# A change to a kernel

A Trainium2 kernel in raw Bass. Each change is traced through the code before it is run; then its result is given, and at the end why.

## The inputs

From the reference program:

~~~python
kernel_name = 'mk_lm_tower_d1_tok_ids256_r4_f9e41c'
~~~

The reference program's inputs, by name, type and shape:

~~~text
x: int32 [16, 128]
fside_BS_continuous_positions: float32 [16, 128]
L0_tok_emb: float32 [64, 64]
L0_tok_locality_shapes: float32 [64, 4]
L0_tok_w1: float32 [128, 64, 7]
L0_tok_b1: float32 [128]
L0_tok_w2: float32 [64, 128, 5]
L0_tok_b2: float32 [64]
L0_tok_w3: float32 [1, 64, 3]
L0_tok_b3: float32 [1]
L0_tok_multiscale_widths: float32 [4]
L0_tok_scale_weights: float32 [4]
L0_attn_log_lambda_real: float32 [64]
L0_attn_lambda_imag: float32 [64]
L0_attn_log_dt: float32 [64]
L0_attn_B: float32 [64, 64]
L0_attn_C_real: float32 [64, 64]
L0_attn_C_imag: float32 [64, 64]
L0_ffn_W1: float32 [64, 256]
L0_ffn_b1: float32 [256]
L0_ffn_Wg: float32 [256, 8]
L0_ffn_bg: float32 [8]
L0_ffn_Wd: float32 [8, 256, 64]
L0_ffn_bd: float32 [8, 64]
~~~

## The kernel

This version passes the check below. Parts that the changes do not touch are left out, as marked.

~~~python
from contextlib import ExitStack
import concourse.bass as bass
import numpy as np
from concourse import mybir
ALU = mybir.AluOpType
ACT = mybir.ActivationFunctionType
F32 = mybir.dt.float32
BF16 = mybir.dt.bfloat16
F32R = mybir.dt.float32r
I32 = mybir.dt.int32
P = 128
NB = 16
G = 4
GB = NB // G
T = GB * P
D = 64
V = 64
NL = 4
NS = 4
C1 = 128
K1, K2, K3 = 7, 5, 3
HID = 256
KH = HID // P
NE = 8
PADX = P + 6
PADH = P + 4
TURN = 2.0 ** 26
TURN_MASK = 0x3FFFFFC
PI_BELOW = 3.1415925
EPS = 1e-5
ROUND = 1.5 * 2.0 ** 23
def columns(*parts):
    at, out = 0, {}
    for name, width in parts:
        out[name] = slice(at, at + width)
        at += width
    return out, at
SMALL, NSMALL = columns(
# ... lines 39 to 41 left out
STATE, NSTATE = columns(("B", 2 * P), ("C_re", D), ("C_im", D), ("W1", HID), ("Wg", KH * NE))
def repeat(ap, axis, n):
    ap = ap.unsqueeze(axis)
    shape = list(ap.shape)
    shape[axis] = n
    return ap.broadcast_to(shape)
def tower(nc, x, positions, small, w1, w2, state, wd, bd, out):
    ctx = ExitStack()
    with ctx:
        def sb(name, shape, dt=F32):
            return ctx.enter_context(nc.sbuf_tensor(name, shape, dt))
        def sem(name):
            return ctx.enter_context(nc.semaphore(name))
        pair = [ctx.enter_context(nc.psum_tensor(f"pair{i}", [P, 2, T], F32)) for i in range(2)]
        bank = [pair[i // 2][:, i % 2, :] for i in range(4)]
        bank += [ctx.enter_context(nc.psum_tensor(f"bank{i}", [P, T], F32))[:, :] for i in range(4, 6)]
        state_bank, layer_bank = bank[4], bank[5]
        hid_pair = ctx.enter_context(nc.psum_tensor("hid_pair", [P, 2, T], F32))
# ... lines 60 to 62 left out
        sm = sb("sm", [P, NSMALL])
# ... lines 64 to 70 left out
        def col(name):
            return sm[:, SMALL[name]]
        identity = sm[:, SMALL["shift"].start + 1:SMALL["shift"].start + 1 + P]
        def shift(k):
            return sm[:, SMALL["shift"].start + k:SMALL["shift"].start + k + P]
# ... lines 76 to 100 left out
        picked = sb("picked", [P, G, GB, D])
        wave = sb("wave", [P, G, NS * T])
        angle = sb("angle", [P, G, NS * T], I32)
        bell = sb("bell", [P, G, NS * T])
        bdr = [bell[0:96, G - 1, k * NE * D:(k + 1) * NE * D] for k in (1, 2)]
        basis = sb("basis", [P, G, T])
        neg_pi = sb("neg_pi", [P, 1])
# ... lines 108 to 121 left out
        W = GB * D
        def spent_rows(k):
            return spent[:, :, k * W:(k + 1) * W].rearrange("p g (b d) -> p g b d", b=GB)
        normed = [spent_rows(0), spent_rows(1)]
        xT, x2T = (spent[:, :, k * W:(k + 1) * W].rearrange("p g (b t) -> p g b t", b=2) for k in (2, 3))
        scaled, result = spent_rows(4), spent_rows(5)
        H = bell[:, :, 0:KH * T].rearrange("p g (k t) -> p g k t", k=KH)
        neg_C_im = sb("neg_C_im", [P, D])
        spar = sb("spar", [P, 32])
        powers = sb("powers", [P, 2, P + 1])
        ptmp = sb("ptmp", [P, 4, P])
        drive_tab = sb("drive_tab", [P, P])
        turn_tab = sb("turn_tab", [P, 2, P])
        decay = sb("decay", [P, GB, P])
        logits = sb("logits", [P, G, GB, NE])
        top = sb("top", [P, G, GB])
        below = sb("below", [P, G, GB, NE])
        chosen = sb("chosen", [P, G, GB, NE], I32)
        expl = sb("expl", [P, G, GB, NE])
        denom = sb("denom", [P, G, GB])
        prob = sb("prob", [P, G, GB])
        with ExitStack() as early:
            def early_sb(name, shape, dt=F32):
                return early.enter_context(nc.sbuf_tensor(name, shape, dt))
            onehot = early_sb("onehot", [P, NB, PADX], F32R)
            onehot_b = early_sb("onehot_b", [V, NB, P], BF16)
            w1p = [early_sb(f"w1p{i}", [P, 4, C1], F32R) for i in range(2)]
            h1 = early_sb("h1", [P, NB, PADH])
            h2 = early_sb("h2", [P, G // 2, GB, P])
        wd_high, wd_low = (sb(f"wd_{n}", [P, KH, NE * D], F32R) for n in ("high", "low"))
        H_high, H_low = (sb(f"H_{n}", [P, 2, KH, T], F32R) for n in ("high", "low"))
        ld = {n: sem(f"ld_{n}") for n in ("x", "pos", "small", "w1", "w2", "state", "wd", "bd")}
        stored = sem("stored")
        dve_chain, pool_chain = sem("dve_chain"), sem("pool_chain")
        s_pad = sem("s_pad")
        s_cst = sem("s_cst")
        s_emb_split = sem("s_emb_split")
        s_onehot = sem("s_onehot")
        s_w1_part = sem("s_w1_part")
        s_bd_part, s_bd_left = sem("s_bd_part"), sem("s_bd_left")
        s_dist, s_picked0 = sem("s_dist"), sem("s_picked0")
        s_copied = [sem("s_copied0"), sem("s_copied1")]
        s_bd_split = sem("s_bd_split")
        s_shapes_mm, s_shapes, s_emb_mm = sem("s_shapes_mm"), sem("s_shapes"), sem("s_emb_mm")
        s_conv1, s_h1 = sem("s_conv1"), sem("s_h1")
        s_conv2, s_h2 = sem("s_conv2"), sem("s_h2")
        s_taps_mm, s_taps = sem("s_taps_mm"), sem("s_taps")
        s_ctx_mm, s_ctx = sem("s_ctx_mm"), sem("s_ctx")
        s_amp_exp, s_negb3 = sem("s_amp_exp"), sem("s_negb3")
        s_gain, s_amps = sem("s_gain"), sem("s_amps")
        s_phase, s_ampden = sem("s_phase"), sem("s_ampden")
        s_z, s_z_pool, s_angle = sem("s_z"), sem("s_z_pool"), sem("s_angle")
        s_square, s_square_pool, s_bell, s_cos = sem("s_square"), sem("s_square_pool"), sem("s_bell"), sem("s_cos")
        s_prod, s_basis, s_basis_pool = sem("s_prod"), sem("s_basis"), sem("s_basis_pool")
        s_sexp, s_spar_neg = sem("s_sexp"), sem("s_spar_neg")
        s_neg_C = sem("s_neg_C")
        s_tables = sem("s_tables")
        s_field, s_ha = sem("s_field"), sem("s_ha")
        s_mv = [sem("s_mv0"), sem("s_mv1")]
        s_rstd = [sem("s_rstd0"), sem("s_rstd1")]
        s_normed = [sem("s_normed0"), sem("s_normed1")]
        s_turn = [sem("s_turn0"), sem("s_turn1")]
        s_xT = [sem("s_xT0"), sem("s_xT1")]
        s_v, s_drive = sem("s_v"), sem("s_drive")
        s_turned = sem("s_turned")
        s_y, s_hb = sem("s_y"), sem("s_hb")
        s_wd_split, s_H_split = sem("s_wd_split"), sem("s_H_split")
        s_hid, s_H = sem("s_hid"), sem("s_H")
        s_logit, s_lread, s_below = sem("s_logit"), sem("s_lread"), sem("s_below")
        s_expl, s_prob = sem("s_expl"), sem("s_prob")
        s_exp_mm = [sem("s_exp_mm0"), sem("s_exp_mm1")]
        s_last_mm, s_last_copied = sem("s_last_mm"), sem("s_last_copied")
        s_result, s_last = sem("s_result"), sem("s_last")
        scale_pairs = [slice(k * T, (k + 2) * T) for k in range(0, NS, 2)]
        def widths_away(engine, g):
            return engine.tensor_tensor(
                wave[:, g, :].rearrange("p (s t) -> p s t", s=NS),
                repeat(dist[:, g * GB:(g + 1) * GB, :].rearrange("p b t -> p (b t)"), 1, NS),
                repeat(inv_width[:, g, :, :].rearrange("p s b -> p (s b)"), 2, P), ALU.mult)
        def z_is_there(engine, g):
            if g < G - 1:
                engine.wait_ge(s_z, g + 1)
            else:
                engine.wait_ge(s_z_pool, 1)
        block = ctx.enter_context(nc.Block())
        @block.sync
        def _(sp):
            sp.dma_start(sm[:, :], small).then_inc(ld["small"], 16)
            for half in range(2):
                rows = slice(half * V, half * V + V)
                sp.dma_start(bytes_pad[rows, :, 3 - half:3 - half + P], repeat(x, 0, V)).then_inc(ld["x"], 16)
            sp.dma_start(posb[:, :, :], repeat(positions, 0, P)).then_inc(ld["pos"], 16)
            sp.dma_start(w2_sb[:, :, :], w2).then_inc(ld["w2"], 16)
            sp.dma_start(st_sb[:, :], state).then_inc(ld["state"], 16)
            sp.dma_start(wd_sb[:, :, :], wd).then_inc(ld["wd"], 16)
            for g in range(G):
                if g < G - 1:
                    sp.wait_ge(s_result, g + 1)
                else:
                    sp.wait_ge(s_last, GB)
                sp.dma_start(out[g * GB:(g + 1) * GB].rearrange("b p d -> p b d"),
                             result[:, g]).then_inc(stored, 16)
            sp.wait_ge(stored, 16 * G)
        @block.gpsimd
        def _(pool):
            count = [0]
            def link(ins):
                count[0] += 1
                ins.then_inc(pool_chain, 1)
                pool.wait_ge(pool_chain, count[0])
            for half in range(2):
                rows = slice(half * V, half * V + V)
                for cols in (slice(0, 3 - half), slice(3 - half + P, PADX)):
                    pool.memset(bytes_pad[rows, :, cols], -1).then_inc(s_pad, 1)
                    pool.wait_ge(s_pad, 1 + 2 * half + (cols.start > 0))
            pool.memset(neg_pi[:, :], -PI_BELOW)
            pool.memset(h1[:, :, 0:2], 0.0)
            pool.memset(h1[:, :, 2 + P:], 0.0)
            pool.memset(ones[:, :], 1.0).then_inc(s_cst, 1)
            pool.memset(picked[:, :, :, :], 0.0).then_inc(s_picked0, 1)
            link(pool.memset(decay[:, :, :], 1.0))
            pool.memset(decay[:, :, 0:1], 0.0)
            link(pool.memset(minus_half[:, :], -0.5))
            slot = iter(range(32))
            def new():
                k = next(slot)
                return spar[:, k:k + 1]
            lam, dt = new(), new()
            pool.wait_ge(s_sexp, 2)
            dtc, hr, hi = new(), new(), new()
            link(pool.tensor_scalar(dtc, dt, 0.005, 0.1, ALU.max, ALU.min))
            link(pool.tensor_tensor(hr, dtc, lam, ALU.mult))
            link(pool.tensor_scalar(hr, hr, -0.5, None, ALU.mult))
            link(pool.tensor_tensor(hi, dtc, col("im"), ALU.mult))
            link(pool.tensor_scalar(hi, hi, 0.5, None, ALU.mult))
            low, high, hi2, d2, n2, inv = new(), new(), new(), new(), new(), new()
            link(pool.tensor_scalar(low, hr, -1.0, 1.0, ALU.mult, ALU.add))
            link(pool.tensor_scalar(high, hr, 1.0, None, ALU.add))
            link(pool.tensor_tensor(hi2, hi, hi, ALU.mult))
            link(pool.tensor_tensor(d2, low, low, ALU.mult))
# ... lines 262 to 267 left out
            link(pool.tensor_tensor(rho2, n2, inv, ALU.mult))
            link(pool.tensor_scalar(zero, rho2, 1e-30, None, ALU.is_lt))
            link(pool.tensor_scalar(rho, rho2, 1e-30, None, ALU.max))
            link(pool.tensor_tensor(irho, rho, minus_half[:, 0:1], ALU.pow))
            link(pool.tensor_tensor(rho, rho2, irho, ALU.mult))
# ... lines 273 to 285 left out
            while m < P:
# ... lines 287 to 293 left out
                m *= 2
            pool.wait_ge(s_dist, 1)
            widths_away(pool, G - 1).then_inc(s_z_pool, 1)
            pool.wait_ge(s_z, 3)
# ... lines 298 to 306 left out
            link(pool.tensor_tensor(t0, b_re, col("half1"), ALU.mult))
            link(pool.tensor_tensor(mix_s, mix_s, t0, ALU.subtract))
            cos_t, sin_t = powers[:, 0, 0:P], powers[:, 1, 0:P]
            link(pool.tensor_scalar(ptmp[:, 0, :], cos_t, mix_c, None, ALU.mult))
            link(pool.tensor_scalar(ptmp[:, 1, :], sin_t, mix_s, None, ALU.mult))
            link(pool.tensor_tensor(drive_tab[:, :], ptmp[:, 0, :], ptmp[:, 1, :], ALU.add))
            def last_tables():
                link(pool.tensor_scalar(ptmp[:, 0, :], cos_t, col("half0"), None, ALU.mult))
                link(pool.tensor_scalar(ptmp[:, 1, :], sin_t, col("half1"), None, ALU.mult))
                link(pool.tensor_tensor(turn_tab[:, 0, :], ptmp[:, 0, :], ptmp[:, 1, :], ALU.subtract))
                link(pool.tensor_scalar(ptmp[:, 2, :], sin_t, col("half0"), None, ALU.mult))
                link(pool.tensor_scalar(ptmp[:, 3, :], cos_t, col("half1"), None, ALU.mult))
                link(pool.tensor_tensor(turn_tab[:, 1, :], ptmp[:, 2, :], ptmp[:, 3, :], ALU.add))
                pool.tensor_scalar(decay[:, :, :], decay[:, :, :], rho, None, ALU.mult).then_inc(s_tables, 1)
            def sum_scales(g):
                pool.wait_ge(s_prod, NS * (g + 1))
                w = bell[:, g, :].rearrange("p (s t) -> p s t", s=NS)
                link(pool.tensor_tensor(w[:, 0:2, :], w[:, 0:2, :], w[:, 2:4, :], ALU.add))
                pool.tensor_tensor(basis[:, g, :], w[:, 0, :], w[:, 1, :], ALU.add).then_inc(s_basis_pool, 1)
            def inv_std(n, g):
                pool.wait_ge(s_mv[n], g + 1)
                link(pool.tensor_scalar(var_eps[:, n, g, :], mean_var[:, n, g, :, 1], EPS, None, ALU.add))
                pool.tensor_scalar(negated[:, n, g, :], mean_var[:, n, g, :, 0], -1.0, None, ALU.mult)
                link(pool.tensor_tensor(rstd[:, n, g, :], var_eps[:, n, g, :], minus_half[:, 0:GB], ALU.pow))
                pool.tensor_tensor(offset[:, n, g, :], negated[:, n, g, :], rstd[:, n, g, :],
                                   ALU.mult).then_inc(s_rstd[n], 1)
            def finish(g):
                if g == 0:
                    pool.wait_ge(s_prob, 1)
                for h in range(2):
                    pool.wait_ge(s_copied[h], NE * (g + 1))
                link(pool.tensor_tensor(
                    scaled[:, g].rearrange("p (b h) d -> p b h d", h=2),
                    picked[:, g].rearrange("p (b h) d -> p b h d", h=2),
                    repeat(prob[:, g].rearrange("p (h b) -> p b h", h=2), 3, D), ALU.mult))
                pool.tensor_tensor(result[:, g], scaled[:, g], h_b[:, g], ALU.add).then_inc(s_result, 1)
            last_tables()
            inv_std(0, 0)
            inv_std(0, 1)
            sum_scales(2)
            inv_std(1, 0)
            sum_scales(3)
            inv_std(0, 2)
# ... lines 350 to 356 left out
        def _(act):
# ... lines 358 to 363 left out
            act.wait_ge(ld["bd"], 16)
            act.copy(bdh[0][:], bd_sb[:]).then_inc(s_bd_part, 1)
            act.wait_ge(s_bd_left, 1)
            act.copy(bdh[1][:], bdr[0]).then_inc(s_bd_part, 1)
            act.wait_ge(s_shapes_mm, 1)
            act.copy(shapes[:, :, :].rearrange("p b c -> p (b c)"), bank[4][:, 0:NB * NL]).then_inc(s_shapes, 1)
            act.wait_ge(s_shapes, 1)
            act.activation(amp_exp[:, :], shapes[:, :, 2], ACT.Exp, scale=-1.0).then_inc(s_amp_exp, 1)
            act.wait_ge(ld["state"], 16)
            act.activation(neg_C_im[:, :], st_sb[:, STATE["C_im"]], ACT.Copy, scale=-1.0).then_inc(s_neg_C, 1)
            act.wait_ge(s_bd_left, 2)
            act.copy(bdh[2][:], bdr[1]).then_inc(s_bd_part, 1)
            def conv1_out(g):
                act.wait_ge(s_conv1, g + 1)
                act.activation(h1[:, g * GB:(g + 1) * GB, 2:2 + P],
                               bank[g].rearrange("p (b s) -> p b s", b=GB), ACT.Gelu,
                               bias=col("b1")).then_inc(s_h1, 1)
            def square(g):
                z_is_there(act, g)
                act.activation(bell[:, g, :], wave[:, g, :], ACT.Square).then_inc(s_square, 1)
            def load_gelu():
                act.activation(unused[:, :], neg_pi[:, :], ACT.Gelu)
            def square_is_there(g):
                if g == 2:
                    act.wait_ge(s_square_pool, 1)
                else:
                    act.wait_ge(s_square, min(g + 1, G - 1))
            def gaussian(g):
                square_is_there(g)
                act.activation(bell[:, g, :], bell[:, g, :], ACT.Exp, scale=-0.5).then_inc(s_bell, 1)
            def cosine(g):
                act.wait_ge(s_angle, g + 1)
                square_is_there(g)
                for part in scale_pairs:
                    act.activation(wave[:, g, part], angle[:, g, part], ACT.Sin, bias=neg_pi[:, 0:1],
                                   scale=2.0 * PI_BELOW / TURN).then_inc(s_cos, 1)
# ... lines 400 to 406 left out
            for q in range(G // 2):
                act.wait_ge(s_conv2, q + 1)
                act.activation(h2[:, q, :, :].rearrange("p b s -> p (b s)"), bank[2 * q], ACT.Gelu,
                               bias=col("b2")).then_inc(s_h2, 1)
            gaussian(0)
            act.wait_ge(s_taps_mm, 1)
            act.copy(taps[:, :, :].rearrange("p b k -> p (b k)"), bank[1][:, 0:NB * K3]).then_inc(s_taps, 1)
            gaussian(1)
            act.wait_ge(s_ctx_mm, 1)
            act.wait_ge(s_negb3, 1)
            act.activation(ctx_exp[:, :], bank[3][:, 0:NB], ACT.Exp, bias=neg_b3[:, 0:1],
                           scale=-1.0).then_inc(s_ctx, 1)
            cosine(0)
            cosine(1)
            def field_out(g):
                act.wait_ge(s_field, g + 1)
                act.copy(h_a[:, g, :, :].rearrange("p b d -> p (b d)"), bank[g][:, 0:GB * D]).then_inc(s_ha, 1)
            def transposed_out(n, g):
                act.wait_ge(s_turn[n], g + 1)
                act.copy((xT, x2T)[n][:, g].rearrange("p b t -> p (b t)"), turn_bank[n]).then_inc(s_xT[n], 1)
            def normalise(n, g):
                act.wait_ge(s_rstd[n], g + 1)
                for b in range(GB):
                    ins = act.activation(normed[n][:, g, b, :], (h_a, h_b)[n][:, g, b, :], ACT.Identity,
                                         scale=rstd[:, n, g, b:b + 1], bias=offset[:, n, g, b:b + 1])
                ins.then_inc(s_normed[n], 1)
            def hidden(g):
                act.wait_ge(s_hid, g + 1)
                for k in range(KH):
                    act.activation(H[:, g, k, :].rearrange("p (h t) -> p h t", h=2),
                                   hid_pair[:, :, k * 2 * P:(k + 1) * 2 * P], ACT.Gelu,
                                   bias=sm[:, SMALL["ffn_b1"].start + k:SMALL["ffn_b1"].start + k + 1]).then_inc(s_H, 1)
            gaussian(2)
            square(3)
            gaussian(3)
            field_out(0)
            cosine(2)
            normalise(0, 0)
            field_out(1)
            transposed_out(0, 0)
            cosine(3)
            load_gelu()
            normalise(0, 1)
            transposed_out(0, 1)
            normalise(1, 0)
# ... lines 452 to 456 left out
            normalise(1, 1)
            transposed_out(1, 1)
            field_out(3)
            hidden(1)
            normalise(0, 3)
            normalise(1, 2)
            transposed_out(0, 3)
            transposed_out(1, 2)
            hidden(2)
            normalise(1, 3)
            transposed_out(1, 3)
            hidden(3)
            act.wait_ge(s_below, G)
            act.activation(expl[:, :, :, :], below[:, :, :, :], ACT.Exp).then_inc(s_expl, 1)
        @block.vector
        def _(dve):
            count = [0]
            def link(ins):
                count[0] += 1
                ins.then_inc(dve_chain, 1)
                dve.wait_ge(dve_chain, count[0])
            dve.wait_ge(ld["small"], 16)
            table = sm[0:V, SMALL["emb"]]
            link(dve.tensor_copy(embp[0][:], table))
            link(dve.tensor_tensor(embr[0][:], table, embp[0][:], ALU.subtract))
            link(dve.tensor_copy(embp[1][:], embr[0][:]))
            link(dve.tensor_tensor(embr[1][:], embr[0][:], embp[1][:], ALU.subtract))
            dve.tensor_copy(embp[2][:], embr[1][:]).then_inc(s_emb_split, 1)
            link(dve.tensor_tensor(scale_w[:, :], col("weights"), col("weights"), ALU.mult))
            dve.wait_ge(ld["w1"], 16)
            dve.tensor_copy(w1p[0][:], w1_sb[:]).then_inc(s_w1_part, 1)
            dve.wait_ge(s_w1_part, 1)
            dve.tensor_tensor(w1p[1][:], w1_sb[:], w1p[0][:].bitcast(F32), ALU.subtract).then_inc(s_w1_part, 1)
            dve.wait_ge(s_pad, 4)
            dve.wait_ge(ld["x"], 32)
            dve.tensor_scalar(onehot_b[:, :, :], bytes_pad[0:V, :, 3:3 + P], sm[0:V, SMALL["value"]], None,
                              ALU.is_equal).then_inc(s_onehot, 1)
            dve.tensor_scalar(onehot[:, :, :], bytes_pad[:, :, :], col("value"), None,
                              ALU.is_equal).then_inc(s_onehot, 1)
            for k in range(2):
                dve.wait_ge(s_bd_part, k + 1)
                dve.tensor_tensor(bdr[k], bd_sb[:] if k == 0 else bdr[0], bdh[k][:], ALU.subtract).then_inc(s_bd_left, 1)
            dve.wait_ge(s_shapes, 1)
            lp = [shapes[:, :, k] for k in range(NL)]
# ... lines 501 to 512 left out
            dve.tensor_scalar(phase[:, :, :, :],
                              repeat(phase_tmp[:, 2, :].rearrange("p (g b) -> p g b", g=G), 2, NS),
                              0.75, TURN, ALU.add, ALU.mult).then_inc(s_phase, 1)
            dve.wait_ge(ld["pos"], 16)
            dve.tensor_tensor(dist[:, :, :], posb[:, :, :], repeat(center[:, :], 2, P),
                              ALU.subtract).then_inc(s_dist, 1)
            dve.wait_ge(s_dist, 1)
            def z(g):
                widths_away(dve, g).then_inc(s_z, 1)
            def turns(g):
                z_is_there(dve, g)
                link(dve.scalar_tensor_tensor(
                    out=angle[:, g, :].rearrange("p (s t) -> p s t", t=P),
                    in0=wave[:, g, :].rearrange("p (s t) -> p s t", t=P), scalar=TURN,
                    in1=repeat(phase[:, g, :, :].rearrange("p s b -> p (s b)"), 2, P),
                    op0=ALU.mult, op1=ALU.add))
                dve.tensor_scalar(angle[:, g, :], angle[:, g, :], TURN_MASK, None,
                                  ALU.bitwise_and).then_inc(s_angle, 1)
            def biases():
                dve.wait_ge(s_bd_part, 3)
                for k in range(3):
                    ins = dve.tensor_copy(bdp[32 * k:32 * k + 32, :], bdh[k][32 * k:32 * k + 32, :])
                ins.then_inc(s_bd_split, 1)
            def split_weights():
                dve.wait_ge(ld["wd"], 16)
                link(dve.tensor_copy(wd_high[:, :, :], wd_sb[:, :, :]))
                dve.tensor_tensor(wd_low[:, :, :], wd_sb[:, :, :], wd_high[:, :, :].bitcast(F32), ALU.subtract).then_inc(s_wd_split, 1)
            def split_hidden(g):
                if g > 1:
                    for h in range(2):
                        dve.wait_ge(s_exp_mm[h], g - 1)
                for k in range(KH):
                    dve.wait_ge(s_H, KH * g + k + 1)
                    link(dve.tensor_copy(H_high[:, g % 2, k, :], H[:, g, k, :]))
                    dve.tensor_tensor(H_low[:, g % 2, k, :], H[:, g, k, :], H_high[:, g % 2, k, :].bitcast(F32),
                                      ALU.subtract).then_inc(s_H_split, 1)
            def gates():
                dve.wait_ge(s_ctx, 1)
                dve.wait_ge(s_ampden, 1)
                for q in range(2):
                    cols = slice(8 * q, 8 * q + 8)
                    ins = dve.scalar_tensor_tensor(
                        out=amp_tmp[:, 1, cols].rearrange("p (r b) -> p r b", r=2),
                        in0=ctx_exp[:, cols].rearrange("p (b r) -> p r b", r=2), scalar=1.0,
                        in1=amp_tmp[:, 0, cols].rearrange("p (r b) -> p r b", r=2), op0=ALU.add, op1=ALU.mult)
                link(ins)
                dve.reciprocal(gain[:, :], amp_tmp[:, 1, :]).then_inc(s_gain, 1)
                dve.wait_ge(s_gain, 1)
                for q in range(2):
                    b = slice(8 * q, 8 * q + 8)
                    dve.wait_ge(s_emb_mm, q + 1)
                    dve.tensor_tensor(amps[:, b, :], bank[4 + q].rearrange("p (b d) -> p b d", d=D),
                                      repeat(gain[:, b], 2, D), ALU.mult).then_inc(s_amps, 1)
            def product(g):
                for s in range(NS):
                    if s % 2 == 0:
                        dve.wait_ge(s_cos, 2 * g + s // 2 + 1)
                    part = slice(s * T, (s + 1) * T)
                    dve.scalar_tensor_tensor(out=bell[:, g, part], in0=bell[:, g, part],
                                             scalar=scale_w[:, s:s + 1], in1=wave[:, g, part],
                                             op0=ALU.mult, op1=ALU.mult).then_inc(s_prod, 1)
            def sum_scales(g):
                dve.wait_ge(s_prod, NS * (g + 1))
                w = bell[:, g, :].rearrange("p (s t) -> p s t", s=NS)
                link(dve.tensor_tensor(w[:, 0:2, :], w[:, 0:2, :], w[:, 2:4, :], ALU.add))
                dve.tensor_tensor(basis[:, g, :], w[:, 0, :], w[:, 1, :], ALU.add).then_inc(s_basis, 1)
            def moments(n, g):
                if n == 0:
                    dve.wait_ge(s_ha, g + 1)
                for b in range(GB):
                    ins = dve.bn_stats(stats[:, n, g, b, :], (h_a, h_b)[n][:, g, b, :])
                link(ins)
                for b in range(GB):
                    ins = dve.bn_aggr(mean_var[:, n, g, b, :], stats[:, n, g, b, :])
                ins.then_inc(s_mv[n], 1)
            def recurrence(g):
# ... lines 589 to 591 left out
                dve.tensor_tensor(drive[:, g, :].rearrange("p (b t) -> p b t", b=GB),
                                  state_bank.rearrange("p (b t) -> p b t", b=GB),
                                  repeat(drive_tab[:, :], 1, GB), ALU.mult).then_inc(s_drive, 1)
                dve.wait_ge(s_drive, g + 1)
                link(dve.tensor_tensor_scan(modes[:, g, :], decay[:, :, :].rearrange("p b t -> p (b t)"),
                                            drive[:, g, :], 0.0, ALU.mult, ALU.add))
                for r in range(2):
                    ins = dve.tensor_tensor(turned[:, g, r, :].rearrange("p (b t) -> p b t", b=GB),
                                            modes[:, g, :].rearrange("p (b t) -> p b t", b=GB),
                                            repeat(turn_tab[:, r, :], 1, GB), ALU.mult)
                ins.then_inc(s_turned, 1)
            def residual(g):
                dve.wait_ge(s_y, g + 1)
                dve.wait_ge(s_ha, g + 1)
                dve.tensor_tensor(h_b[:, g, :, :].rearrange("p b d -> p (b d)"),
                                  h_a[:, g, :, :].rearrange("p b d -> p (b d)"),
                                  layer_bank[:, 0:GB * D], ALU.add).then_inc(s_hb, 1)
                dve.wait_ge(s_hb, g + 1)
                moments(1, g)
            def route(g):
                dve.wait_ge(s_logit, g + 1)
                dve.tensor_tensor(logits[:, g, :, :], logit_bank[:, 0:GB * NE].rearrange("p (b e) -> p b e", b=GB),
                                  repeat(col("bg"), 1, GB), ALU.add).then_inc(s_lread, 1)
                dve.wait_ge(s_lread, g + 1)
                link(dve.tensor_reduce(top[:, g, :], logits[:, g, :, :], mybir.AxisListType.X, ALU.max))
                dve.tensor_tensor(below[:, g, :, :], logits[:, g, :, :],
                                  repeat(top[:, g, :], 2, NE), ALU.subtract).then_inc(s_below, 1)
                dve.wait_ge(s_below, g + 1)
                link(dve.tensor_scalar(chosen[:, g, :, :], below[:, g, :, :], 0.0, None, ALU.is_ge))
            def pick(g, h):
                if g == 0:
                    dve.wait_ge(s_picked0, 1)
                dve.wait_ge(s_exp_mm[h], g + 1)
                for e in reversed(range(NE)):
                    if e < NE - 1:
                        dve.wait_ge(s_copied[h], NE * g + NE - 1 - e)
                    dve.copy_predicated(
                        picked[:, g, :, :].rearrange("p (b h) d -> p h b d", h=2)[:, h],
                        repeat(chosen[:, g, 2 * h:2 * h + 2, e], 2, D),
                        pair[h][:, :, e * D:(e + 1) * D]).then_inc(s_copied[h], 1)
            def pick_last(jj):
                dve.wait_ge(s_last_mm, jj + 1)
                for e in reversed(range(NE)):
                    if e < NE - 1:
                        dve.wait_ge(s_last_copied, NE * jj + NE - 1 - e)
                    dve.copy_predicated(
                        picked[:, G - 1, 2 * jj + 1, :], repeat(chosen[:, G - 1, 2 + jj, e:e + 1], 2, D)[:, 0],
                        pair[1][:, jj, e * D:(e + 1) * D]).then_inc(s_last_copied, 1)
            def probability():
                dve.wait_ge(s_expl, 1)
                link(dve.tensor_reduce(denom[:, :, :].rearrange("p g b -> p (g b)"),
                                       expl[:, :, :, :].rearrange("p g b e -> p (g b) e"),
                                       mybir.AxisListType.X, ALU.add))
                dve.reciprocal(prob[:, :, :], denom[:, :, :]).then_inc(s_prob, 1)
            def finish_last(b):
                dve.scalar_tensor_tensor(
                    out=result[:, G - 1, b, :], in0=picked[:, G - 1, b, :],
                    scalar=prob[:, G - 1, 2 * (b % 2) + b // 2:2 * (b % 2) + b // 2 + 1],
                    in1=h_b[:, G - 1, b, :], op0=ALU.mult, op1=ALU.add).then_inc(s_last, 1)
            z(0)
            dve.wait_ge(s_phase, 1)
            turns(0)
            z(1)
            turns(1)
            z(2)
            turns(2)
            dve.wait_ge(s_amp_exp, 1)
            dve.tensor_scalar(amp_tmp[:, 0, :], amp_exp[:, :], 1.0, None, ALU.add).then_inc(s_ampden, 1)
            biases()
            turns(3)
# ... lines 662 to 680 left out
            residual(2)
            pick(0, 0)
            split_hidden(1)
            route(1)
            recurrence(3)
            pick(0, 1)
            residual(3)
            pick(1, 0)
            split_hidden(2)
            route(2)
            pick(1, 1)
            pick(2, 0)
            split_hidden(3)
            pick(2, 1)
            route(3)
            pick(3, 0)
            probability()
            dve.wait_ge(s_prob, 1)
            dve.wait_ge(s_copied[0], NE * G)
            finish_last(0)
            finish_last(2)
            for jj in range(2):
                pick_last(jj)
                dve.wait_ge(s_last_copied, NE * (jj + 1))
                finish_last(2 * jj + 1)
        @block.tensor
        def _(pe):
            def keep_warm(n, free):
                for _ in range(n):
                    pe.matmul(bank[free], w1p[0][:, 0, :], w1p[0][:].rearrange("p j c -> p (j c)"),
                              start=True, stop=True)
            pe.wait_ge(s_w1_part, 1)
            keep_warm(9, 7)
            pe.wait_ge(s_emb_split, 1)
            pe.wait_ge(s_onehot, 1)
            def look_up(where, b, cols):
                for part in range(3):
                    mm = pe.matmul(where, onehot_b[:, b, :], embp[part][:, cols],
                                   start=(part == 0), stop=(part == 2))
                return mm
            for b in range(NB):
                mm = look_up(bank[4][:, b * NL:(b + 1) * NL], b, slice(D, D + NL))
            mm.then_inc(s_shapes_mm, 1)
            pe.wait_ge(s_w1_part, 2)
# ... lines 725 to 751 left out
            for q in range(2):
                for b in range(8):
                    mm = look_up(bank[4 + q][:, b * D:(b + 1) * D], 8 * q + b, slice(0, D))
                mm.then_inc(s_emb_mm, 1)
            pe.wait_ge(s_taps, 1)
# ... lines 757 to 760 left out
            def field(g):
                pe.wait_ge(s_amps, g // 2 + 1)
                if g < 2:
                    pe.wait_ge(s_basis, g + 1)
                else:
                    pe.wait_ge(s_basis_pool, g - 1)
                for b in range(GB):
                    mm = pe.matmul(bank[g][:, b * D:(b + 1) * D], basis[:, g, b * P:(b + 1) * P],
                                   amps[:, g * GB + b, :], start=True, stop=True)
                mm.then_inc(s_field, 1)
            def turn(n, g):
                pe.wait_ge(s_normed[n], g + 1)
                if n == 0 and g:
                    pe.wait_ge(s_drive, g)
                if n == 1 and g:
                    pe.wait_ge(s_H, KH * g)
                for c in range(2):
                    mm = pe.transpose(turn_bank[n][:, c * P:(c + 1) * P],
                                      normed[n][:, g, 2 * c:2 * c + 2, :].rearrange("p b d -> p (b d)"), identity)
                mm.then_inc(s_turn[n], 1)
            def inputs_in(g):
                if g == 0:
                    pe.wait_ge(ld["state"], 16)
                pe.wait_ge(s_xT[0], g + 1)
                for h in range(2):
                    mm = pe.matmul(state_bank[:, h * 2 * P:(h + 1) * 2 * P], B_rows[h],
                                   xT[:, g].rearrange("p b t -> p (b t)"), start=True, stop=True)
                mm.then_inc(s_v, 1)
            def outputs(g):
                if g == 0:
                    pe.wait_ge(s_neg_C, 1)
                pe.wait_ge(s_turned, g + 1)
                if g:
                    pe.wait_ge(s_hb, g)
                for j in range(GB):
                    b = 2 * (j % 2) + j // 2
                    for r, c in ((0, C_re), (1, neg_C_im[:, :])):
                        mm = pe.matmul(layer_bank[:, b * D:(b + 1) * D], turned[:, g, r, j * P:(j + 1) * P], c,
                                       start=(r == 0), stop=(r == 1))
                mm.then_inc(s_y, 1)
            def hidden(g):
                pe.wait_ge(s_xT[1], g + 1)
                if g:
                    pe.wait_ge(s_lread, g)
                for k in range(KH):
                    for h in range(2):
                        rows = slice(h * D, (h + 1) * D)
                        mm = pe.matmul(hid_pair[:, h, k * 2 * P:(k + 1) * 2 * P], W1[rows, k * P:(k + 1) * P],
                                       x2T[rows, g].rearrange("p b t -> p (b t)"), start=True, stop=True)
                mm.then_inc(s_hid, 1)
            def gate(g):
                pe.wait_ge(s_H, KH * (g + 1))
                for j in range(GB):
                    for k in range(KH):
                        mm = pe.matmul(logit_bank[:, j * NE:(j + 1) * NE], H[:, g, k, j * P:(j + 1) * P], Wg[:, k, :],
                                       start=(k == 0), stop=(k == KH - 1))
                mm.then_inc(s_logit, 1)
            def experts(g, h):
                pe.wait_ge(s_H_split, KH * (g + 1))
                if g == 0:
                    pe.wait_ge(s_wd_split, 1)
                    pe.wait_ge(s_bd_split, 1)
                if g == 0:
                    pe.wait_ge(s_ha, 2 * h + 2)
                if g:
                    pe.wait_ge(s_copied[h], NE * g)
                for jj in range(2):
                    j = 2 * h + jj
                    for k in range(KH):
                        cols = slice(j * P, (j + 1) * P)
                        for n, (hidden_part, weights) in enumerate((
                                (H_high, wd_high), (H_high, wd_low), (H_low, wd_high))):
                            pe.matmul(pair[h][:, jj, :], hidden_part[:, g % 2, k, cols], weights[:, k, :],
                                      start=(k == 0 and n == 0), stop=False)
                    mm = pe.matmul(pair[h][:, jj, :], ones[:, :], bdp[:, :], start=False, stop=True)
                    if (g, h) == (G - 1, 1):
                        mm.then_inc(s_last_mm, 1)
                if (g, h) != (G - 1, 1):
                    mm.then_inc(s_exp_mm[h], 1)
            keep_warm(30, 7)
            field(0)
# ... lines 842 to 883 left out
def _pack(table, width, **parts):
    out = np.zeros((P, width), np.float32)
    for name, a in parts.items():
        out[0:a.shape[0], table[name]] = a.reshape(a.shape[0], -1)
    return out
def _rows(a):
    return np.broadcast_to(a.reshape(1, -1), (P, a.size))
def kernel(x, fside_BS_continuous_positions, L0_tok_emb, L0_tok_locality_shapes, L0_tok_w1, L0_tok_b1,
# ... lines 892 to 905 left out
        SMALL, NSMALL, shift=shift,
# ... lines 907 to 914 left out
        ffn_b1=a["L0_ffn_b1"].reshape(KH, P).T, bg=_rows(a["L0_ffn_bg"]))
# ... lines 916 to 922 left out
    state = _pack(
        STATE, NSTATE, B=B_rows.reshape(P, 2 * P), C_re=twice(a["L0_attn_C_real"].T),
# ... lines 925 to 933 left out
    ins = [nc.dram_tensor(n, v.shape, mybir.dt.from_np(v.dtype), kind="ExternalInput").ap()
           for n, v in arrays.items()]
    out = nc.dram_tensor("out", (NB, P, D), F32, kind="ExternalOutput").ap()
# ... lines 937 to 940 left out
~~~

## The check

Each version is built for the chip and then run in the instruction-level simulator with its race detector on. The run must end, and the outputs must be finite and agree with the reference within bounds. A version can fail by a data race, a semaphore race, a deadlock, NaN or inf, wrong values, a read of memory that it has not written, or a refusal by the build. The simulator fills memory that was never written with NaN and refuses most reads of bytes that still belong to an earlier tile. The race detector takes semaphore waits and drains, with what follows from them, as order. Queue order serves between TensorE's matmuls and transposes, except in the row-tile case below; on another engine it does not order a compute instruction's write after an earlier compute instruction's read, whatever the distance. It also counts as data races, when nothing orders them, two engines on one PSUM bank and 32-partition quadrant, reads included; two matmuls from different row tiles of one tiling mode into one bank and quadrant; and two Pool instructions in which different Q7 cores both read or both write the same 16 partitions, the cores being counted from each operand's start partition. A wait on an engine's compute instruction covers its earlier compute instructions. Most reads of SBUF or PSUM bytes last written under another tensor's name are refused, padding included.

## Change 1, to the kernel above

~~~diff
--- before.py
+++ after.py
@@ -133,10 +133,11 @@
         drive_tab = sb("drive_tab", [P, P])
         turn_tab = sb("turn_tab", [P, 2, P])
         decay = sb("decay", [P, GB, P])
-        logits = sb("logits", [P, G, GB, NE])
+        ladder = sb("ladder", [P, G, GB, 2 * NE - 2])
+        logits = ladder[:, :, :, 0:NE]
         top = sb("top", [P, G, GB])
         below = sb("below", [P, G, GB, NE])
-        chosen = sb("chosen", [P, G, GB, NE], I32)
+        later = sb("later", [P, G, GB, NE - 1], I32)
         expl = sb("expl", [P, G, GB, NE])
         denom = sb("denom", [P, G, GB])
         prob = sb("prob", [P, G, GB])
@@ -159,7 +160,7 @@
         s_onehot = sem("s_onehot")
         s_w1_part = sem("s_w1_part")
         s_bd_part, s_bd_left = sem("s_bd_part"), sem("s_bd_left")
-        s_dist, s_picked0 = sem("s_dist"), sem("s_picked0")
+        s_dist = sem("s_dist")
         s_copied = [sem("s_copied0"), sem("s_copied1")]
         s_bd_split = sem("s_bd_split")
         s_shapes_mm, s_shapes, s_emb_mm = sem("s_shapes_mm"), sem("s_shapes"), sem("s_emb_mm")
@@ -186,11 +187,11 @@
         s_turned = sem("s_turned")
         s_y, s_hb = sem("s_y"), sem("s_hb")
         s_wd_split, s_H_split = sem("s_wd_split"), sem("s_H_split")
-        s_hid, s_H = sem("s_hid"), sem("s_H")
+        s_hid, s_H, s_H_high = sem("s_hid"), sem("s_H"), sem("s_H_high")
         s_logit, s_lread, s_below = sem("s_logit"), sem("s_lread"), sem("s_below")
         s_expl, s_prob = sem("s_expl"), sem("s_prob")
         s_exp_mm = [sem("s_exp_mm0"), sem("s_exp_mm1")]
-        s_last_mm, s_last_copied = sem("s_last_mm"), sem("s_last_copied")
+        s_last_mm = sem("s_last_mm")
         s_result, s_last = sem("s_result"), sem("s_last")
         scale_pairs = [slice(k * T, (k + 2) * T) for k in range(0, NS, 2)]
         def widths_away(engine, g):
@@ -238,7 +239,6 @@
             pool.memset(h1[:, :, 0:2], 0.0)
             pool.memset(h1[:, :, 2 + P:], 0.0)
             pool.memset(ones[:, :], 1.0).then_inc(s_cst, 1)
-            pool.memset(picked[:, :, :, :], 0.0).then_inc(s_picked0, 1)
             link(pool.memset(decay[:, :, :], 1.0))
             pool.memset(decay[:, :, 0:1], 0.0)
             link(pool.memset(minus_half[:, :], -0.5))
@@ -334,7 +334,7 @@
                 if g == 0:
                     pool.wait_ge(s_prob, 1)
                 for h in range(2):
-                    pool.wait_ge(s_copied[h], NE * (g + 1))
+                    pool.wait_ge(s_copied[h], g + 1)
                 link(pool.tensor_tensor(
                     scaled[:, g].rearrange("p (b h) d -> p b h d", h=2),
                     picked[:, g].rearrange("p (b h) d -> p b h d", h=2),
@@ -436,6 +436,12 @@
                     act.activation(H[:, g, k, :].rearrange("p (h t) -> p h t", h=2),
                                    hid_pair[:, :, k * 2 * P:(k + 1) * 2 * P], ACT.Gelu,
                                    bias=sm[:, SMALL["ffn_b1"].start + k:SMALL["ffn_b1"].start + k + 1]).then_inc(s_H, 1)
+                    if k == 0 and g > 1:
+                        for h in range(2):
+                            act.wait_ge(s_exp_mm[h], g - 1)
+                    act.activation(H_high[:, g % 2, k, :].rearrange("p (h t) -> p h t", h=2),
+                                   hid_pair[:, :, k * 2 * P:(k + 1) * 2 * P], ACT.Gelu,
+                                   bias=sm[:, SMALL["ffn_b1"].start + k:SMALL["ffn_b1"].start + k + 1]).then_inc(s_H_high, 1)
             gaussian(2)
             square(3)
             gaussian(3)
@@ -466,7 +472,7 @@
             normalise(1, 3)
             transposed_out(1, 3)
             hidden(3)
-            act.wait_ge(s_below, G)
+            act.wait_ge(s_below, 1)
             act.activation(expl[:, :, :, :], below[:, :, :, :], ACT.Exp).then_inc(s_expl, 1)
         @block.vector
         def _(dve):
@@ -542,8 +548,7 @@
                     for h in range(2):
                         dve.wait_ge(s_exp_mm[h], g - 1)
                 for k in range(KH):
-                    dve.wait_ge(s_H, KH * g + k + 1)
-                    link(dve.tensor_copy(H_high[:, g % 2, k, :], H[:, g, k, :]))
+                    dve.wait_ge(s_H_high, KH * g + k + 1)
                     dve.tensor_tensor(H_low[:, g % 2, k, :], H[:, g, k, :], H_high[:, g % 2, k, :].bitcast(F32),
                                       ALU.subtract).then_inc(s_H_split, 1)
             def gates():
@@ -613,40 +618,42 @@
                 dve.tensor_tensor(logits[:, g, :, :], logit_bank[:, 0:GB * NE].rearrange("p (b e) -> p b e", b=GB),
                                   repeat(col("bg"), 1, GB), ALU.add).then_inc(s_lread, 1)
                 dve.wait_ge(s_lread, g + 1)
-                link(dve.tensor_reduce(top[:, g, :], logits[:, g, :, :], mybir.AxisListType.X, ALU.max))
-                dve.tensor_tensor(below[:, g, :, :], logits[:, g, :, :],
-                                  repeat(top[:, g, :], 2, NE), ALU.subtract).then_inc(s_below, 1)
-                dve.wait_ge(s_below, g + 1)
-                link(dve.tensor_scalar(chosen[:, g, :, :], below[:, g, :, :], 0.0, None, ALU.is_ge))
+                link(dve.tensor_tensor(ladder[:, g, :, 8:12], ladder[:, g, :, 0:8:2], ladder[:, g, :, 1:8:2], ALU.max))
+                link(dve.tensor_tensor(ladder[:, g, :, 12:14], ladder[:, g, :, 8:12:2], ladder[:, g, :, 9:12:2],
+                                       ALU.max))
+                link(dve.tensor_tensor(later[:, g, :, :], ladder[:, g, :, 0:14:2], ladder[:, g, :, 1:14:2], ALU.is_lt))
+            def softmax_in():
+                link(dve.tensor_tensor(top[:, :, :], ladder[:, :, :, 12], ladder[:, :, :, 13], ALU.max))
+                dve.tensor_tensor(below[:, :, :, :], logits, repeat(top[:, :, :], 3, NE),
+                                  ALU.subtract).then_inc(s_below, 1)
+            def knock_out(g, h, rows, level):
+                n, first = NE >> (level + 1), (0, 4, 6)[level]
+                held = pair[h][:, rows, :].rearrange("p j (e two d) -> p j e two d", two=2, d=D << level)
+                return dve.copy_predicated(
+                    held[:, :, 0:n, 0, 0:D],
+                    repeat(later[:, g, 2 * h + rows.start:2 * h + rows.stop, first:first + n], 3, D),
+                    held[:, :, 0:n, 1, 0:D])
             def pick(g, h):
-                if g == 0:
-                    dve.wait_ge(s_picked0, 1)
                 dve.wait_ge(s_exp_mm[h], g + 1)
-                for e in reversed(range(NE)):
-                    if e < NE - 1:
-                        dve.wait_ge(s_copied[h], NE * g + NE - 1 - e)
-                    dve.copy_predicated(
-                        picked[:, g, :, :].rearrange("p (b h) d -> p h b d", h=2)[:, h],
-                        repeat(chosen[:, g, 2 * h:2 * h + 2, e], 2, D),
-                        pair[h][:, :, e * D:(e + 1) * D]).then_inc(s_copied[h], 1)
-            def pick_last(jj):
-                dve.wait_ge(s_last_mm, jj + 1)
-                for e in reversed(range(NE)):
-                    if e < NE - 1:
-                        dve.wait_ge(s_last_copied, NE * jj + NE - 1 - e)
-                    dve.copy_predicated(
-                        picked[:, G - 1, 2 * jj + 1, :], repeat(chosen[:, G - 1, 2 + jj, e:e + 1], 2, D)[:, 0],
-                        pair[1][:, jj, e * D:(e + 1) * D]).then_inc(s_last_copied, 1)
+                for level in range(3):
+                    link(knock_out(g, h, slice(0, 2), level))
+                dve.tensor_copy(picked[:, g, :, :].rearrange("p (b h) d -> p h b d", h=2)[:, h],
+                                pair[h][:, :, 0:D]).then_inc(s_copied[h], 1)
+            def pick_last(h, jj):
+                if h == 1:
+                    dve.wait_ge(s_last_mm, jj + 1)
+                for level in range(3):
+                    link(knock_out(G - 1, h, slice(jj, jj + 1), level))
             def probability():
                 dve.wait_ge(s_expl, 1)
                 link(dve.tensor_reduce(denom[:, :, :].rearrange("p g b -> p (g b)"),
                                        expl[:, :, :, :].rearrange("p g b e -> p (g b) e"),
                                        mybir.AxisListType.X, ALU.add))
                 dve.reciprocal(prob[:, :, :], denom[:, :, :]).then_inc(s_prob, 1)
-            def finish_last(b):
+            def finish_last(h, jj):
+                b, j = 2 * jj + h, 2 * h + jj
                 dve.scalar_tensor_tensor(
-                    out=result[:, G - 1, b, :], in0=picked[:, G - 1, b, :],
-                    scalar=prob[:, G - 1, 2 * (b % 2) + b // 2:2 * (b % 2) + b // 2 + 1],
+                    out=result[:, G - 1, b, :], in0=pair[h][:, jj, 0:D], scalar=prob[:, G - 1, j:j + 1],
                     in1=h_b[:, G - 1, b, :], op0=ALU.mult, op1=ALU.add).then_inc(s_last, 1)
             z(0)
             dve.wait_ge(s_phase, 1)
@@ -693,16 +700,17 @@
             split_hidden(3)
             pick(2, 1)
             route(3)
-            pick(3, 0)
+            softmax_in()
+            dve.wait_ge(s_exp_mm[0], G)
+            for jj in range(2):
+                pick_last(0, jj)
             probability()
             dve.wait_ge(s_prob, 1)
-            dve.wait_ge(s_copied[0], NE * G)
-            finish_last(0)
-            finish_last(2)
             for jj in range(2):
-                pick_last(jj)
-                dve.wait_ge(s_last_copied, NE * (jj + 1))
-                finish_last(2 * jj + 1)
+                finish_last(0, jj)
+            for jj in range(2):
+                pick_last(1, jj)
+                finish_last(1, jj)
         @block.tensor
         def _(pe):
             def keep_warm(n, free):
@@ -773,7 +781,7 @@
                 if n == 0 and g:
                     pe.wait_ge(s_drive, g)
                 if n == 1 and g:
-                    pe.wait_ge(s_H, KH * g)
+                    pe.wait_ge(s_H_high, KH * g)
                 for c in range(2):
                     mm = pe.transpose(turn_bank[n][:, c * P:(c + 1) * P],
                                       normed[n][:, g, 2 * c:2 * c + 2, :].rearrange("p b d -> p (b d)"), identity)
@@ -823,7 +831,7 @@
                 if g == 0:
                     pe.wait_ge(s_ha, 2 * h + 2)
                 if g:
-                    pe.wait_ge(s_copied[h], NE * g)
+                    pe.wait_ge(s_copied[h], g)
                 for jj in range(2):
                     j = 2 * h + jj
                     for k in range(KH):
~~~

### Trace

1. Diff in order.
 - `logits` becomes columns 0:8 of `ladder` [P,4,4,14]. `chosen` becomes `later` [P,4,4,7] I32.
 - `s_picked0`, `s_last_copied` and the `picked` memset go. `s_H_high` comes.
 - Pool `finish` waits `s_copied[h] >= g+1`.
 - ACT `hidden` gains a second Gelu per k, from `hid_pair` into `H_high`, with waits on `s_exp_mm` for g > 1.
 - The ACT softmax waits `s_below >= 1`.
 - DVE `split_hidden` drops its copy.
 - `route` builds the ladder, and `softmax_in` is new. `pick`, `pick_last` and `finish_last` now work in place in `pair`.
 - PE `turn` waits `s_H_high`, and `experts` waits `s_copied[h] >= g`. `gate` is unchanged.

2. Ladder indices. Columns 8:12 are max(0,1), (2,3), (4,5), (6,7). Columns 12:14 are max(8,9) and max(10,11). `later[k] = ladder[2k] < ladder[2k+1]` for k = 0..6, from `0:14:2` and `1:14:2`, seven each. Every stage is linked, so each read follows its write. The flags 0:4, 4:6 and 6:7 match `(0, 4, 6)[level]`.

3. `knock_out`. Level 0 has d=64 and e=4: experts 1,3,5,7 replace 0,2,4,6. Level 1 has d=128 and n=2: columns of experts 2 and 6 replace 0 and 4. Level 2 has d=256 and n=1: expert 4's place replaces expert 0's. The winner ends in columns 0:64. On a tie `is_lt` is false and the lower index stays, as the old reversed loop left it. Values agree.

4. Operand rules. `copy_predicated` has its mask in SBUF, one tensor input in PSUM and an fp32 output in PSUM. The Trainium skill's PSUM page forbids a second PSUM tensor input and narrow writes; neither occurs here, the destination being an output. The mask has three free dims (j stride 7, n, broadcast D). Pool's `finish` product already needs three free dims that do not merge for `prob`. `finish_last` takes one PSUM input, with `h_b` and `prob` in SBUF. No refusal follows.

5. Is `picked` needed zero? `tensor_copy` now writes all of [P,2,64] for each h, and `finish` waits for both h. For g=3 `picked` is not read, since `finish_last` reads `pair`. That closes the removed memset.

6. Counts. `s_copied[h]` rises once for g = 0,1,2, to 3. `experts(3,h)` waits 3. `s_exp_mm[0]` reaches 4 and DVE waits `G`=4; `s_exp_mm[1]` reaches 3 and `pick(2,1)` waits 3. `s_last_mm` reaches 1, then 2. `s_last` gets four increments, and SP waits 4. With h=1, jj=0, DVE works in `pair[1][:,0]` while PE fills `pair[1][:,1]`, another bank. In `finish_last`, b=2jj+h gives j=2h+jj, the old mapping.

7. Softmax. `softmax_in` follows `route(3)`, so all four ladders exist. `top` is linked, and `below` increments `s_below` once, where ACT waits 1. `probability` waits `s_expl`. Closed.

8. Does `H_high` reuse race? For g=2 ACT waits `s_exp_mm[h] >= 1`; for g=3, >= 2. `experts(g-2)` followed `s_H_split`, so DVE's read of the old `H_high` is also behind. For g=0 the storage may overlay early tensors. ACT has waited `s_hid`, behind PE's earlier reads of onehots and conv data. DVE waits `s_H_high`, which follows `H` on ACT. Closed by these waits.

9. Can the new ACT wait deadlock? `hidden(2)` needs `experts(0,1)`. `turn(1,3)` needs `normalise(1,3)`, which needs `residual(3)`, after `pick(0,1)`; so `experts(0,1)` already precedes it. `hidden(3)` needs `experts(1,1)`, which needs `pick(0,1)`; DVE reaches that with inputs produced before ACT's `hidden(2)`. PE's call order is left out (kernel), so a `gate` placed ahead is not excluded, but nothing printed makes a cycle.

10. Who protects `hid_pair` now? The old last read of group g was the Gelu k=1 carrying `s_H` = 2g+2. Now a further Gelu reads `hid_pair[:, :, 256:512]`, both banks, and carries only `s_H_high` = 2g+2. `turn(1,g+1)` waits `s_H_high`, and it precedes PE `hidden(g+1)`, so those two writers are safe.

11. Does `gate` write one of those banks? The definition of `logit_bank` is left out. PSUM has 8 banks: `pair` takes four, `bank` 4 and 5 two, `hid_pair` two, so `logit_bank` lies in one of them. The experts fill all 512 columns of each `pair` bank, with no wait on `s_lread`. `state_bank` is filled by `inputs_in`, also without it. `layer_bank` is written by `outputs` under `s_hb` only. The sole PE wait on `s_lread` stands in `hidden(g)`, which writes `hid_pair`. So the printed waits place the logits in `hid_pair`.

12. Follow g=3. ACT: Gelu k=1 into `H` makes `s_H` = 8, then Gelu k=1 into `H_high` still reads both banks of `hid_pair`. PE: `gate(3)` has only `pe.wait_ge(s_H, KH * (g + 1))`, 8, and writes `logit_bank`. Columns differ, but the Trainium skill's PSUM page says any two engines on one bank and quadrant collide, whatever the columns. Could an earlier PE wait cover it? `turn(1,4)` does not exist. `experts(2,1)` waits `s_H_split` 6 and `s_copied[1]` 2, from `pick(1,1)`, before `split_hidden(3)`. `experts(3,0)`, with `s_H_split` 8, would cover it. DVE does `route(3)` before its wait for `experts(3,0)`, which suggests but does not prove that `gate(3)` comes first. For g < 3 an earlier `turn(1,g+1)` could cover `gate(g)`; that order is left out too.

13. Weighing. The routing tree, counts and in-place picks hold. The fault to be met first is the second Gelu's read of `hid_pair` against `gate`'s matmul, released by the preceding `s_H` increment. It rests on the bank inferred from the `s_lread` wait and on the likely place of `gate(3)`. A deadlock is possible but less supported. The forecast is a data race on a PSUM bank.

Verdict before the run: it fails with a data race (chance of passing: 35 in 100).

### Result

The version failed with a data race.

~~~text
PsumBankConflict: PSUM bank conflict (core 0): PE WRITE(hid_pair) and the earlier Activation READ(hid_pair) both use PSUM bank 6, partitions 0-31, and nothing orders them: the earlier instruction is Activation instruction #57 and engine PE is only synchronized with Activation instructions through #56.
Prior Instruction I-425 : ACT Activation out=[dt.float32r@H_high_set+512:[[2048, 128], [1, 512]]] in=[dt.float32@hid_pair_set+256:[[1024, 128], [512, 2], [1, 256]], dt.float32@sm_set+223:[[232, 128], [1, 1]], 1, 0] func=ActivationFunctionType.Gelu  update:S[s_H_high]++1
Current Instruction I-1193 :  PE Matmult wait:S[s_H]>=2 out=[dt.float32@hid_pair_set:[[1024, 128], [1, 8]]] in=[dt.float32@st_sb_set+640:[[656, 128], [1, 8]], dt.float32@bell_set:[[8192, 128], [1, 128]]] start_tensor_calc=True stop_tensor_calc=False tile_size=(128, 128) tile_position=(0, 0) 
~~~

## Trying a fix

Step 12 found this fault, though the message meets it at `gate(0)`: the PE Matmult waits `s_H`>=2, reaching only Activation #56, while Gelu #57, signalling `s_H_high`, still reads `hid_pair` in bank 6. `gate` must wait for `s_H_high`, as `turn` already does.

~~~diff
--- before.py
+++ after.py
@@ -818,5 +818,5 @@
                 mm.then_inc(s_hid, 1)
             def gate(g):
-                pe.wait_ge(s_H, KH * (g + 1))
+                pe.wait_ge(s_H_high, KH * (g + 1))
                 for j in range(GB):
                     for k in range(KH):
~~~

The last `s_H_high` increment of group g comes with the final `hid_pair` read, and waiting for it also covers the earlier writes of `H`. Its count is again KH per group. No new cycle is likely: the ACT waits on `s_exp_mm` already precede the second `s_H` increment. The remaining risk is a hidden fault, such as storage reused by `H_high` or the in-place picks. A pass is the likelier result. Chance of passing: 83 in 100.

The patched version passed the check.

The pass confirms that `s_H_high` orders `gate` after the last Gelu read of `hid_pair`, and no deadlock was reported; the patched version was not run on a chip. The patch cures the fault and keeps all of the change. It gives up only the overlap of `gate` with that Gelu, which the shared bank forbids. The try's "final `hid_pair` read" is ScalarE's final read only: `route` on DVE reads the logits there later, and PE `hidden` waits `s_lread` for it. Merely putting the `H_high` Gelu before the one carrying `s_H` would not do: `split_hidden` reads `H` on `s_H_high`, which would then come before the other Gelu. That wait would have to go back to `s_H` as well; this is untried.

## Why change 1 failed

The waits that release a PSUM bank to another engine must cover the last earlier access of each engine that used it, reads included, because the check counts two engines on one bank and 32-partition quadrant even at disjoint columns. Before the change, the k=1 Gelu carrying `s_H` was ScalarE's last read of `hid_pair` in its group, so the `gate` wait was enough.

A chip can be harmed (not run): the Trainium skill's PSUM page says a TensorE write and a ScalarE read overlapping in one bank and quadrant raise `PSUM_COLLISION`, and colliding readers mostly get wrong data, even at disjoint columns.

The trace in hindsight. The forecast was right. Step 10 found the extra reader and step 12 the `gate` wait that does not cover it.

Step 11 is false in "`layer_bank` is written by `outputs` under `s_hb` only": `outputs` also waits `pe.wait_ge(s_turned, g + 1)` and, at g=0, `s_neg_C`. Its conclusion stands, since neither is `s_lread`.

Step 11 inferred the place of `logit_bank` because its definition is left out; the message's `hid_pair` and bank 6 confirm it. Step 12 followed g=3 on a guess about PE order and left g < 3 open; the reported pair is g=0, so `turn(1,1)` did not cover `gate(0)`.

Step 9's possible deadlock did not appear: the patched version keeps the `s_exp_mm` waits in `hidden` where the change put them, and its run ended.

Step 10 calls the k=1 Gelu the old last read of group g. That holds for ScalarE only: with the logits in `hid_pair`, `route` on DVE reads that tensor later, and PE `hidden` waits `s_lread` for it.

To carry over. When a second read of a PSUM bank is added after the instruction whose increment releases it, check every engine waiting on that semaphore, including writers of other columns of the same bank.
